# A change to a kernel

A Trainium2 kernel in raw Bass. Each change is traced through the code before it is run; then its result is given, and at the end why.

## The inputs

From the reference program:

~~~python
kernel_name = 'mk_cond_seq_d2_seqx_r8_4e81e3'
~~~

The reference program's inputs, by name, type and shape:

~~~text
x: float32 [2, 512, 144]
cond_1152: float32 [2, 144]
L0_cond_w_adaln: float32 [144, 864]
L0_cond_b_adaln: float32 [864]
L0_cond_w_qkv: float32 [144, 432]
L0_cond_b_qkv: float32 [432]
L0_cond_w_proj: float32 [144, 144]
L0_cond_b_proj: float32 [144]
L0_cond_w_gate: float32 [144, 4]
L0_cond_w1: float32 [4, 144, 576]
L0_cond_b1: float32 [4, 576]
L0_cond_w2: float32 [4, 576, 144]
L0_cond_b2: float32 [4, 144]
L1_cond_w_qkv: float32 [144, 432]
L1_cond_b_qkv: float32 [432]
L1_cond_w_proj: float32 [144, 144]
L1_cond_b_proj: float32 [144]
L1_cond_w_fc1: float32 [144, 576]
L1_cond_b_fc1: float32 [576]
L1_cond_w_fc2: float32 [576, 144]
L1_cond_b_fc2: float32 [144]
L1_cond_w_ada: float32 [144, 864]
L1_cond_b_ada: float32 [864]
~~~

## The kernel

This version passes the check below. Parts that the changes do not touch are left out, as marked.

~~~python
from contextlib import ExitStack
import concourse.bass as bass
from concourse import mybir
F32 = mybir.dt.float32
BF16 = mybir.dt.bfloat16
I32 = mybir.dt.int32
ALU = mybir.AluOpType
ACT = mybir.ActivationFunctionType
AX = mybir.AxisListType
P = 128
B, N, C = 2, 512, 144
NT = N // P
NH, HD = 16, 9
NP = NH // 2
CR = C - P
E, HID = 4, 4 * C
CH = E * HID // P
E2 = E // 2
CHH = CH // 2
CH1 = -(-HID // P)
L = 2
EPS = 1e-6
SCALE = HD ** -0.5
PARTS = 3
PAIRS = 6
PROWS = PAIRS * HD
MPARTS = 2
SROWS = PROWS + MPARTS
HALF = 64
QRUNS = ((0, 0, 3), (1, 3, 2), (2, 5, 1))
KRUNS = ((0, 3), (3, 2), (5, 1))
G = 4
HG = NH // G
OW = 32
LEAD = 14
STACK = {0: ((0, 2), (16, 1), (32, 0)), 1: ((49, 1), (65, 0)), 2: ((82, 0),)}
BIAS_ROWS = (48, 81, 98)
ROWS = 99
MASK1, MASK2 = 49, 82
WCOLS = {}
# ... lines 41 to 45 left out
WN = _at
UNITS = NP * NT
GU = 2 * NT
def attention(first, last, after, done=0):
    s = []
    total = UNITS * last + UNITS
    unit = [UNITS * first + done]
    def maximum():
        u = unit[0]
        if u >= total:
            return []
        unit[0] += 1
        out = [("max", u)]
        if u % GU == 0 and u > UNITS * first:
            out += [("msplit", u // GU - 1, 0)]
        if u % GU == 1 and u > UNITS * first + 1:
            out += [("msplit", u // GU - 1, 1), ("mturn", u // GU - 1)]
        if u == total - 1:
            out += [("msplit", u // GU, 0), ("msplit", u // GU, 1), ("mturn", u // GU)]
        return out
    while unit[0] < UNITS * first + LEAD:
        s += maximum()
    before = None
    for n in range(first, last + 1):
        for g in range(HG):
            for k in range(NT):
                s += [("slot", n, g, k, 0)] + maximum() + [("slot", n, g, k, 1)] + maximum()
                if before is not None:
                    s += [("sum",) + before]
                    if before[2] == NT - 1:
                        s += [("ocopy",) + before[:2]]
                    if before[2] == 0 and before[:2] != (first, 0):
                        prev = HG * before[0] + before[1] - 1
                        s += [("oturn", prev // HG, prev % HG)]
                before = (n, g, k)
                s += after.get((n, g, k), [])
    s += [("sum",) + before, ("ocopy",) + before[:2], ("oturn",) + before[:2]]
    return s
def qkv(l, b):
    return [("qk", l, b, c) for c in (2, 0, 1)] + [("v", l, b, k) for k in range(NT // 2)]
def moe(b, tail):
    s = [("fc1", b, 0, 0, CHH)]
    s += [("fc2", b, e, j) for e in range(E2) for j in range(2)]
    s += [("fc1", b, 1, 0, CHH)]
    s += [("fc2", b, E2 + e, j) for e in range(E2) for j in range(2)]
    return s + tail
def schedule():
    s = [("ada", 0, 0), ("ln", 0, 0, 0), ("ada", 0, 1), ("ada", 0, 2), ("turn", 0, 0, "qkv"), ("ln", 0, 1, 0)]
    s += qkv(0, 0) + [("turn", 0, 1, "qkv"), ("ada", 1, 0), ("ada", 1, 1)] + qkv(0, 1) + [("ada", 1, 2)]
    after = {(1, 0, 3): [("osplit", 0, 0)], (1, 1, 0): [("turn", 0, 0, "proj")],
             (1, 1, 2): [("proj", 0, 0), ("ln", 0, 0, 1)],
             (1, 3, 0): [("turn", 0, 0, "mlp")], (1, 3, 1): [("gate", 0)]}
    s += attention(0, 1, after)
    s += [("osplit", 0, 1), ("turn", 0, 1, "proj"), ("proj", 0, 1), ("ln", 0, 1, 1)]
    s += moe(0, [("addmoe", 0)])
    s += [("turn", 0, 1, "mlp"), ("gate", 1), ("ln", 1, 0, 0)]
    m1 = moe(1, [("addmoe", 1)])
    s += m1[:3] + [("turn", 1, 0, "qkv")] + m1[3:5] + qkv(1, 0) + m1[5:]
    s += [("ln", 1, 1, 0)]
    after = {(2, 0, 3): [("turn", 1, 1, "qkv")], (2, 1, 0): [("qk", 1, 1, 2)], (2, 1, 1): [("qk", 1, 1, 0)],
             (2, 1, 2): [("qk", 1, 1, 1)], (2, 1, 3): [("v", 1, 1, 0)], (2, 2, 0): [("v", 1, 1, 1)],
             (3, 0, 3): [("osplit", 1, 0)], (3, 1, 0): [("turn", 1, 0, "proj")],
             (3, 1, 2): [("proj", 1, 0), ("ln", 1, 0, 1)],
             (3, 3, 0): [("turn", 1, 0, "mlp")]}
    s += attention(2, 3, after)
    s += [("osplit", 1, 1), ("mlp1", 0, 0, 1), ("turn", 1, 1, "proj"), ("proj", 1, 1), ("ln", 1, 1, 1),
          ("mlp1", 0, 1, CH1), ("mlp2", 0, 0), ("mlp2", 0, 1), ("turn", 1, 1, "mlp"),
          ("mlp1", 1, 0, CH1), ("mlp2", 1, 0), ("mlp2", 1, 1)]
    return s
SCHED = schedule()
LATE0, LATE1 = 10, 6
PIECES = (((0, 2), (2, NP)), ((0, 4), (4, NP)), ((0, 2), (2, NP)), ((0, 4), (4, NP)))
LOADS = 8
def banks_used(stage):
    kind = stage[0]
# ... lines 121 to 124 left out
    if kind in ("qk", "v", "mturn"):
        return 0, 1
    if kind in ("fc1", "mlp1"):
        return 0, stage[-1] - stage[-2]
    if kind == "slot":
        return 0, 2
    if kind in ("max", "oturn", "proj", "gate", "fc2", "mlp2"):
        return 1, 0
    return 0, 0
S_AT, T_AT = [0], [0]
# ... lines 135 to 138 left out
WHERE = {_stage: _i for _i, _stage in enumerate(SCHED)}
assert len(WHERE) == len(SCHED)
def t_end(*stage):
    return T_AT[WHERE[stage] + 1]
def s_end(*stage):
    return S_AT[WHERE[stage] + 1]
def scores_ended(n):
    return t_end("slot", n, HG - 1, NT - 1, 1)
def hidden_parts(e):
    lo, parts = (e % E2) * HID, []
    while lo < (e % E2 + 1) * HID:
        hi = min((lo // P + 1) * P, (e % E2 + 1) * HID)
        parts.append((lo // P, lo % P, lo % P + hi - lo))
        lo = hi
    return parts
def hidden_made(i, c):
    for j in range(i - 1, -1, -1):
        if SCHED[j][0] in ("fc1", "mlp1") and SCHED[j][-2] <= c < SCHED[j][-1]:
            return T_AT[j] + c - SCHED[j][-2] + 1
def build(nc, t, out):
    ctx = ExitStack()
    with ctx:
        def sb(name, shape, dt=F32):
            return ctx.enter_context(nc.sbuf_tensor(name, shape, dt))
        def sem(name):
            return ctx.enter_context(nc.semaphore(name))
        S_BANKS = [ctx.enter_context(nc.psum_tensor(f"sbank{i}", [P, 2, 512], F32)) for i in range(2)]
        T_BANKS = [ctx.enter_context(nc.psum_tensor(f"tbank{i}", [P, 512], F32)) for i in range(3)]
        O_BANK = ctx.enter_context(nc.psum_tensor("obank", [P, 512], F32))
        NS, NTB = len(S_BANKS), len(T_BANKS)
        qk_dram = nc.dram_tensor("qk_parts", (B * L, 2, PROWS, NH, N), BF16, kind="Internal").ap()
        mod_dram = nc.dram_tensor("modulation", (L, 3, B, 2, C), F32, kind="Internal").ap()
        ident = sb("ident", [P, P])
# ... lines 172 to 175 left out
        before = sb("before", [P, E, E])
# ... lines 177 to 179 left out
        wproj = [sb(f"wproj{l}", [P, C]) for l in range(L)]
# ... lines 181 to 206 left out
        Qs = [sb(f"Qs{b}", [P, NP, N], BF16) for b in range(B)]
        Ks = [sb(f"Ks{b}", [P, NP, N], BF16) for b in range(B)]
        Va = [sb(f"Va{b}", [P, NT, NH, OW]) for b in range(B)]
        probs = sb("prob", [P, 2, G, N])
        oT = sb("oT", [P, 2, N])
        nmax = sb("nmax", [P, 2, 2, GU])
        mpart = sb("mpart", [P, 2, 2, MPARTS, GU], BF16)
        mT = sb("mT", [2 * MPARTS * GU, 2, P], BF16)
        rec = [sb(f"rec{i}", [P, NT, G]) for i in range(2)]
        big = sb("big", [P, CHH * N])
        hmid = big[:, :].rearrange("p (c n) -> p c n", n=N)
# ... lines 218 to 225 left out
        lg = sb("lg", [P, NT, E])
# ... lines 227 to 233 left out
        attn = sb("attn", [P, NT, C])
# ... lines 235 to 243 left out
        s_full, s_free = sem("s_full"), sem("s_free")
# ... lines 245 to 254 left out
        qk_split = sem("qk_split")
        qk_out = [sem(f"qk_out{n}") for n in range(B * L)]
        qk_in = [[sem(f"qk_in{n}_{i}") for i in range(len(PIECES[n]))] for n in range(B * L)]
        m_first = sem("m_first")
        m_split = sem("m_split")
        m_in = [sem(f"m_in{i}") for i in range(4)]
        p_used = sem("p_used")
        o_copied = sem("o_copied")
        x_ready = sem("x_ready")
# ... lines 264 to 270 left out
        def _(sp):
            def row(v):
                return v.rearrange("(a n) -> a n", a=1)
# ... lines 274 to 304 left out
            for i, stage in enumerate(SCHED):
# ... lines 306 to 339 left out
                if stage[0] == "slot" and stage[4] == 0 and late:
                    if not waited[0]:
                        sp.wait_ge(mod_out, 16 * (3 * L - 1))
                        waited[0] = True
                    done, place, source = late.pop(0)
                    sp.dma_start(place, source).then_inc(done, 16)
                if stage[0] == "mturn":
# ... lines 347 to 349 left out
                    for par in range(2):
                        r = HALF * par + PROWS
                        sp.dma_start(Qs[b][r:r + MPARTS, hp:hp + 2, :],
                                     mT[MPARTS * GU * par:MPARTS * GU * (par + 1), m % 2, :]).then_inc(m_in[m % 4], 16)
        @block.gpsimd
        def _(pool):
            G_ = nc.gpsimd
# ... lines 357 to 360 left out
            def load_raw(name):
                done = ld_raw[name != "qkv0"]
                w, bias = sources[name]
                a, n = WCOLS[name]
                for rows in STACK.values():
                    lo, k = rows[0][0], len(rows)
                    if name == "w1":
                        for e in range(E):
                            src = t[w][e, P:C, :].unsqueeze(0).to_broadcast([k, CR, HID])
                            pool.dma_start(wraw[lo:lo + k * CR, a + e * HID:a + (e + 1) * HID], src).then_inc(done, 16)
                    else:
                        src = t[w][P:C, :].unsqueeze(0).to_broadcast([k, CR, n])
                        pool.dma_start(wraw[lo:lo + k * CR, a:a + n], src).then_inc(done, 16)
                for r in BIAS_ROWS:
                    if bias is not None:
                        src = t[bias].rearrange("e h -> (e h)") if name == "w1" else t[bias]
                        pool.dma_start(wraw[r:r + 1, a:a + n], src.rearrange("(o n) -> o n", o=1)).then_inc(done, 16)
            step = [0]
            def link(ins):
                step[0] += 1
                ins.then_inc(pool_step, 1)
                pool.wait_ge(pool_step, step[0])
            def split_weights(a, n):
                raw, stk = wraw[:, a:a + n], wstk[:, a:a + n]
                link(G_.tensor_copy(stk, raw))
                link(G_.tensor_scalar(stk, stk, mask1[0:ROWS, 0:1], 0.0, ALU.mult, ALU.add))
                link(G_.tensor_tensor(raw, raw, stk, ALU.add))
                link(G_.tensor_copy(stk, raw))
                link(G_.tensor_scalar(stk, stk, mask2[0:ROWS, 0:1], 0.0, ALU.mult, ALU.add))
                return G_.tensor_tensor(stk, raw, stk, ALU.add)
# ... lines 391 to 403 left out
            G_.affine_select(out=before[:, :, :], in_=before[:, :, :], compare_op=ALU.is_gt, fill=0.0, base=0,
                             pattern=[[1, E], [-1, E]], channel_multiplier=0).then_inc(c_ready, 1)
            pool.wait_ge(c_ready, 1)
            pool.wait_ge(ld_raw[0], 16 * 6)
            split_weights(*WCOLS["qkv0"]).then_inc(w_split, 1)
            pool.wait_ge(w_split, 1)
            for name in sources:
                if name != "qkv0":
                    load_raw(name)
            pool.wait_ge(ld_raw[1], 16 * (5 * 3 + 3 * E + 5 * 3))
            pool.wait_ge(qk_split, 3)
            for name, last in (("proj0", "gate"), ("w1", "w1"), ("qkv1", "fc1")):
                a = WCOLS[name][0]
                split_weights(a, sum(WCOLS[last]) - a).then_inc(w_split, 1)
        @block.vector
        def _(dve):
            V = nc.vector
            step = [0]
            def signal(ins):
                step[0] += 1
                ins.then_inc(dve_step, 1)
                return step[0]
            def link(ins):
                dve.wait_ge(dve_step, signal(ins))
            def take(at):
                dve.wait_ge(s_full, at + 1)
                return S_BANKS[at % NS]
            turned = {b: [s for s in SCHED if s[0] == "turn" and s[2] == b] for b in range(B)}
            prepared = [0, 0]
            def natural_free(b):
                if prepared[b]:
                    dve.wait_ge(t_full, t_end(*turned[b][prepared[b] - 1]))
                prepared[b] += 1
# ... lines 437 to 455 left out
            def heads_innermost(l):
                a = WCOLS[f"qkv{l}"][0]
                for src, dst in ((wqkv[l][:, :], wqk[l][:, :]), (wstk[:, a:a + 3 * C], wqk_stk[l][:, :])):
                    for w in range(2):
                        heads = src[:, w * C:(w + 1) * C].rearrange("p (i a d) -> p d a i", a=2, d=HD)
                        for par in range(2):
                            to = dst[:, w * P:(w + 1) * P].rearrange("p (d a i) -> p d a i", a=2, i=NP)
                            V.tensor_copy(to[:, :, par], heads[:, 0:HD - 1, par])
                        lo = 2 * P + w * NH
                        ins = V.tensor_copy(dst[:, lo:lo + NH].rearrange("p (a i) -> p a i", a=2),
                                            heads[:, HD - 1])
                ins.then_inc(w_ready, 1)
# ... lines 468 to 480 left out
                def centre(tiles):
                    for k in tiles:
                        ins = V.scalar_tensor_tensor(hN[b][:, k, :], x[:, b, k, :], mv[:, b, k, 0:1],
                                                     mod[l][:, b, scale, :], ALU.subtract, ALU.mult)
                    return ins
# ... lines 486 to 524 left out
            def advance():
                while beside:
                    if next(beside[0], "ended") != "ended":
                        return
                    beside.pop(0)
            def finish():
                while beside:
                    advance()
            def gate_rows(l, b, gate):
                return mod[l][:, b, gate, :].unsqueeze(1).to_broadcast([P, NT, C])
            def split_chunk(c, copied):
                rows = (P, P, 2 * NH)[c]
                f, q = qkf[0:rows, c, :], qkp[0:rows, c, :, :]
                dve.wait_ge(t_free, copied)
                done = signal(V.tensor_tensor(f, f, q[:, 0, :], ALU.subtract))
                yield
                dve.wait_ge(dve_step, done)
                done = signal(V.tensor_copy(q[:, 1, :], f))
                yield
                dve.wait_ge(dve_step, done)
                V.tensor_tensor(q[:, 2, :], f, q[:, 1, :], ALU.subtract).then_inc(qk_split, 1)
# ... lines 546 to 558 left out
            def add_gated(l, b):
                done = signal(V.tensor_tensor(y[b][:, :, :], y[b][:, :, :], gate_rows(l, b, 5), ALU.mult))
                yield
                dve.wait_ge(dve_step, done)
                ins = V.tensor_tensor(x[:, b], x[:, b], y[b][:, :, :], ALU.add)
                if l:
                    ins.then_inc(x_ready, 1)
                    return
                done = signal(ins)
                yield
                dve.wait_ge(dve_step, done)
# ... lines 570 to 580 left out
            for i, stage in enumerate(SCHED):
# ... lines 582 to 620 left out
                elif kind == "proj":
                    _, l, b = stage
                    finish()
                    dve.wait_ge(mod_in[l][1], 16)
                    bank = take(s_at)
                    V.tensor_tensor(attn[:, :, :].rearrange("p (i t) c -> p i t c", i=2),
                                    bank[:, :, 0:2 * C].rearrange("p i (t c) -> p i t c", t=2),
                                    gate_rows(l, b, 2).rearrange("p (i t) c -> p i t c", i=2),
                                    ALU.mult).then_inc(s_free, 1)
                    dve.wait_ge(s_free, s_at + 1)
                    link(V.tensor_tensor(x[:, b], x[:, b], attn[:, :, :], ALU.add))
                elif kind == "gate":
                    b = stage[1]
                    bank = take(s_at)
                    V.tensor_copy(lg[:, :, :], bank[:, 0, 0:NT * E].rearrange("p (t e) -> p t e", e=E))\
                        .then_inc(s_free, 1)
                    dve.wait_ge(s_free, s_at + 1)
                    me = lg[:, :, :].unsqueeze(3).to_broadcast([P, NT, E, E])
                    other = lg[:, :, :].unsqueeze(2).to_broadcast([P, NT, E, E])
# ... lines 640 to 652 left out
                    V.tensor_tensor(cw[b][:, :, :], gex[:, :, :], gsum[:, :].unsqueeze(2).to_broadcast([P, NT, E]),
                                    ALU.mult).then_inc(cw_ready, 1)
                    beside.append(bias_of_experts(b))
                elif kind == "fc1":
# ... lines 657 to 661 left out
                elif kind == "fc2":
# ... lines 663 to 665 left out
                    elif j == 0:
                        dve.wait_ge(s_free, s_at)
                    bank = take(s_at)
                    for k in range(2):
                        ins = V.scalar_tensor_tensor(y[b][:, 2 * j + k, :], bank[:, k, 0:C],
                                                     cw[b][:, 2 * j + k, e:e + 1], y[b][:, 2 * j + k, :],
                                                     ALU.mult, ALU.add)
                    ins.then_inc(s_free, 1)
                    for _ in range(6):
                        advance()
                elif kind == "addmoe":
                    b = stage[1]
                    dve.wait_ge(s_free, s_at)
                    beside.append(add_gated(0, b))
                    finish()
                elif kind == "mlp2":
                    _, b, j = stage
                    tiles = slice(2 * j, 2 * j + 2)
                    bank = take(s_at)
                    V.tensor_tensor(y[b][:, tiles, :], bank[:, :, 0:C],
                                    bfc2[:, :].unsqueeze(1).to_broadcast([P, 2, C]), ALU.add).then_inc(s_free, 1)
                    dve.wait_ge(s_free, s_at + 1)
                    link(V.tensor_tensor(y[b][:, tiles, :], y[b][:, tiles, :], gate_rows(1, b, 5)[:, tiles, :], ALU.mult))
                    V.tensor_tensor(x[:, b, tiles, :], x[:, b, tiles, :], y[b][:, tiles, :], ALU.add)\
# ... lines 690 to 692 left out
                elif kind == "max":
                    u = stage[1]
                    m, j = u // GU, u % GU
                    if j == 0 and m >= 2:
                        dve.wait_ge(m_split, m - 1)
                    bank = take(s_at)
                    V.tensor_reduce(nmax[:, m % 2, :, j:j + 1], bank[:, :, :], AX.X, ALU.max,
                                    negate=True).then_inc(s_free, 1)
                    advance()
                elif kind == "msplit":
                    _, m, second = stage
                    if second:
                        dve.wait_ge(m_first, m + 1)
                        V.tensor_tensor(mpart[:, m % 2, :, 1, :], nmax[:, m % 2, :, :], mpart[:, m % 2, :, 0, :],
                                        ALU.subtract).then_inc(m_split, 1)
                    else:
                        if m >= 2:
                            dve.wait_ge(t_full, t_end("mturn", m - 2))
                        dve.wait_ge(s_free, s_end("max", GU * m + GU - 1))
                        V.tensor_copy(mpart[:, m % 2, :, 0, :], nmax[:, m % 2, :, :]).then_inc(m_first, 1)
                elif kind == "oturn":
                    _, n, g = stage
                    b = n % B
                    o = take(s_at)[:, 0, :].rearrange("p (t g w) -> p t g w", t=NT, g=G)
                    of = rec[g % 2][:, :, :]
                    link(V.reciprocal(of, o[:, :, :, HD]))
                    dst = oN[b][:, :, g * G * HD:(g + 1) * G * HD].rearrange("p t (g d) -> p t g d", d=HD)
                    V.tensor_tensor(dst, o[:, :, :, 0:HD], of.unsqueeze(3).to_broadcast([P, NT, G, HD]),
                                    ALU.mult).then_inc(s_free, 1)
                    if g == HG - 1:
                        dve.wait_ge(s_free, s_at + 1)
        @block.scalar
        def _(act):
            A = nc.scalar
            def take(at):
                act.wait_ge(t_full, at + 1)
                return T_BANKS[at % NTB]
            act.dma_start(cT[:, :], t["cond_1152"][:, 0:P].rearrange("b c -> c b"),
                          allow_slow_non_contiguous=True).then_inc(ld_c, 16)
            act.dma_start(cTr[:, :], t["cond_1152"][:, P:C].rearrange("b c -> c b"),
                          allow_slow_non_contiguous=True).then_inc(ld_c, 16)
            for i, stage in enumerate(SCHED):
                kind, t_at = stage[0], T_AT[i]
                if kind == "ada":
                    _, l, part = stage
                    if stage[1:] == (0, 0):
                        act.wait_ge(ld_c, 32)
                        A.activation(ex[:, :], cT[:, :], ACT.Exp, scale=-1.0).then_inc(silu_exp, 1)
                        A.activation(exr[:, :], cTr[:, :], ACT.Exp, scale=-1.0).then_inc(silu_exp, 1)
# ... lines 742 to 760 left out
                elif kind == "qk":
# ... lines 762 to 767 left out
                    A.activation(qkf[0:rows, c, :], bank[0:rows, :], ACT.Copy)
                    A.activation(qkp[0:rows, c, 0, :], bank[0:rows, :], ACT.Copy).then_inc(t_free, 1)
                elif kind == "v":
                    _, l, b, k = stage
                    n = B * l + b
                    if n < B:
                        act.wait_ge(v_ready[n], 1)
                    else:
                        act.wait_ge(p_used, NT * HG * (n - 1))
                    bank = take(t_at)
                    A.activation(Va[b][:, 2 * k:2 * k + 2, :, 0:HD],
                                 bank[:, 0:2 * C].rearrange("p (t h d) -> p t h d", t=2, d=HD),
                                 ACT.Copy).then_inc(t_free, 1)
                elif kind == "gate":
                    b = stage[1]
                    act.wait_ge(logit_ready, b + 1)
                    if b:
                        act.wait_ge(cw_ready, b)
                    A.activation(gex[:, :, :], lg[:, :, :], ACT.Exp).then_inc(gate_exp, 1)
                elif kind in ("fc1", "mlp1"):
                    lo, hi = stage[-2:]
                    prev = [j for j in range(i) if SCHED[j][0] in ("fc2", "mlp2")]
                    if prev and lo == 0:
                        act.wait_ge(s_full, S_AT[prev[-1] + 1])
                    if kind == "fc1" and stage[1:] == (0, 0, 0, CHH):
                        act.wait_ge(w_split, 4)
                    for c in range(lo, hi):
                        rows = P if kind == "fc1" else min(P, HID - c * P)
                        bank = take(t_at + c - lo)
                        A.activation(hmid[0:rows, c, :], bank[0:rows, :], ACT.Gelu_apprx_tanh).then_inc(t_free, 1)
                elif kind == "slot":
                    _, n, g, k, half = stage
                    done = NT * (HG * n + g) + k
                    if done >= 2 and half == 0:
                        act.wait_ge(p_used, done - 1)
                    for j in range(2):
                        bank = take(t_at + j)
                        A.activation(probs[:, k % 2, 2 * half + j, :], bank[:, :], ACT.Exp, scale=SCALE)\
                            .then_inc(t_free, 1)
                elif kind == "mturn":
                    m = stage[1]
                    if m >= 2:
                        act.wait_ge(m_in[(m - 2) % 4], 32 * ((m - 2) // 4 + 1))
                    bank = take(t_at)
                    A.activation(mT[:, m % 2, :], bank[0:2 * MPARTS * GU, 0:P // 2].bitcast(BF16), ACT.Copy)\
                        .then_inc(t_free, 1)
                elif kind == "ocopy":
                    _, n, g = stage
                    gn = HG * n + g
                    act.wait_ge(p_used, NT * (gn + 1))
                    if gn >= 2:
                        act.wait_ge(s_full, s_end("oturn", (gn - 2) // HG, (gn - 2) % HG))
                    A.activation(oT[:, gn % 2, :], O_BANK[:, :], ACT.Copy).then_inc(o_copied, 1)
            stores = [(s[1], s[2]) for s in SCHED if s[0] == "mlp2"]
            for at, (b, j) in enumerate(stores):
                tiles = slice(2 * j, 2 * j + 2)
                act.wait_ge(x_ready, at + 1)
                act.dma_start(out[b].rearrange("(t p) c -> p t c", p=P)[:, tiles, :],
                              x[:, b, tiles, :]).then_inc(stored, 16)
            act.wait_ge(stored, 16 * len(stores))
        @block.tensor
        def _(pe):
            M = nc.tensor
            turns = [0, 0]
            def fill_s(at):
                if at >= NS:
                    pe.wait_ge(s_free, at - NS + 1)
                return S_BANKS[at % NS]
            def fill_t(at):
                if at >= NTB:
                    pe.wait_ge(t_free, at - NTB + 1)
                return T_BANKS[at % NTB]
            def stacked(name, lo, hi):
                a, _ = WCOLS[name]
                return wstk[:, a + lo:a + hi]
            for i, stage in enumerate(SCHED):
# ... lines 844 to 873 left out
                elif kind == "qk":
# ... lines 875 to 882 left out
                    M.matmul(bank[0:cols, :], wqk_stk[l][:, lo:lo + cols], s[:, :],
                             start=False, stop=True).then_inc(t_full, 1)
                elif kind == "v":
                    _, l, b, k2 = stage
                    h, s = hT["a", b], hS["a", b]
                    pe.wait_ge(*((ld_qkv, 16) if l == 0 else (ld_w[1], 16 * LATE1)))
                    bank = fill_t(t_at)
                    for k in range(2):
# ... lines 891 to 896 left out
                elif kind == "proj":
                    _, l, b = stage
                    h, s = hT["a", b], hS["a", b]
                    pe.wait_ge(t_free, t_end("turn", l, b, "proj"))
                    pe.wait_ge(w_split, 2 if l == 0 else 4)
                    pe.wait_ge(ld_w[l], 16 * (LATE1 if l else LATE0))
                    bank = fill_s(s_at)
                    for k in range(NT):
                        at, to = slice(k * P, (k + 1) * P), bank[:, k // 2, k % 2 * C:(k % 2 + 1) * C]
                        M.matmul(to, h[:, at], wproj[l][:, :], start=True, stop=False)
                        ins = M.matmul(to, s[:, at], stacked(f"proj{l}", 0, C), start=False, stop=True)
                    ins.then_inc(s_full, 1)
                elif kind == "gate":
                    b = stage[1]
                    h, s = hT["b", b], hS["b", b]
                    pe.wait_ge(t_free, t_end("turn", 0, b, "mlp"))
                    bank = fill_s(s_at)
                    for k in range(NT):
                        at, to = slice(k * P, (k + 1) * P), bank[:, 0, k * E:(k + 1) * E]
                        M.matmul(to, h[:, at], wgate[:, :], start=True, stop=False)
                        ins = M.matmul(to, s[:, at], stacked("gate", 0, E), start=False, stop=True)
                    ins.then_inc(s_full, 1)
                elif kind in ("fc1", "mlp1"):
                    b = stage[1]
                    h, s = hT["b", b], hS["b", b]
                    name, w, base = ("w1", w1, CHH * stage[2]) if kind == "fc1" else ("fc1", wfc1, 0)
                    first, last = stage[-2:]
                    pe.wait_ge(w_split, 3 if kind == "fc1" else 4)
                    pe.wait_ge(t_free, t_end("turn", 0 if kind == "fc1" else 1, b, "mlp"))
                    for c in range(first, last):
                        rows = P if kind == "fc1" else min(P, HID - c * P)
# ... lines 928 to 932 left out
                elif kind in ("fc2", "mlp2"):
# ... lines 934 to 939 left out
                    for k in range(2):
                        at = slice((2 * j + k) * P, (2 * j + k + 1) * P)
                        for c, lo, hi in parts:
                            if k == 0:
                                pe.wait_ge(t_free, hidden_made(i, c))
                            if kind == "fc2":
                                chunk = CHH * (stage[2] // E2) + c
                                w = w2[lo:hi, chunk * C:(chunk + 1) * C]
                            else:
                                w = wfc2[lo:hi, c, :]
                            ins = M.matmul(bank[:, k, 0:C], hmid[lo:hi, c, at], w,
                                           start=(c == parts[0][0]), stop=(c == parts[-1][0]))
                    ins.then_inc(s_full, 1)
                elif kind == "max":
                    u = stage[1]
                    n, hp, k = u // UNITS, u % UNITS // NT, u % NT
                    b, at = n % B, slice(k * P, (k + 1) * P)
                    for piece, (lo, _) in enumerate(PIECES[n]):
                        if k == 0 and hp == lo:
                            pe.wait_ge(qk_in[n][piece], 16 * LOADS)
                    bank = fill_s(s_at)
                    for par in range(2):
                        rows = slice(HALF * par, HALF * par + PROWS)
                        ins = M.matmul(bank[:, par, :], Qs[b][rows, hp, at], Ks[b][rows, hp, :], start=True, stop=True)
                    ins.then_inc(s_full, 1)
                elif kind == "mturn":
                    m = stage[1]
                    pe.wait_ge(m_split, m + 1)
                    view = fill_t(t_at)[0:2 * MPARTS * GU, 0:P // 2].bitcast(BF16)
                    M.transpose(view, mpart[:, m % 2].rearrange("p a i u -> p (a i u)"), identb[:, :])\
                        .then_inc(t_full, 1)
                elif kind == "slot":
                    _, n, g, k, half = stage
                    b, hp, at = n % B, 2 * g + half, slice(k * P, (k + 1) * P)
                    if k == 0 and half == 0:
                        m = HG * n + g
                        pe.wait_ge(m_in[m % 4], 32 * (m // 4 + 1))
                    for par in range(2):
                        rows = slice(HALF * par, HALF * par + SROWS)
                        bank = fill_t(t_at + par)
                        M.matmul(bank[:, :], Ks[b][rows, hp, at], Qs[b][rows, hp, :],
                                 start=True, stop=True).then_inc(t_full, 1)
                elif kind == "sum":
                    _, n, g, k = stage
                    b, gn = n % B, HG * n + g
                    if k == 0 and gn:
                        pe.wait_ge(o_copied, gn)
                    pe.wait_ge(t_free, t_end("slot", n, g, k, 1))
                    for j in range(G):
                        ins = M.matmul(O_BANK[OW * j:OW * (j + 1), :], Va[b][:, k, G * g + j, :],
# ... lines 990 to 992 left out
                elif kind == "oturn":
                    _, n, g = stage
                    gn = HG * n + g
                    pe.wait_ge(o_copied, gn + 1)
                    bank = fill_s(s_at)
                    for q in range(NT):
                        ins = M.transpose(bank[:, 0, q * P:(q + 1) * P], oT[:, gn % 2, q * P:(q + 1) * P], ident[:, :])
                    ins.then_inc(s_full, 1)
def kernel(**inputs):
    import numpy as _np
    import concourse.bacc as _bacc
    from concourse import mybir as _mybir
    from concourse.bass_utils import run_bass_kernel_spmd as _run
    nc = _bacc.Bacc("TRN2", target_bir_lowering=False, num_devices=1)
    arrays, args = {}, {}
    for name, value in inputs.items():
        a = _np.ascontiguousarray(value)
        arrays[f"in_{name}_dram"] = a
        args[name] = nc.dram_tensor(f"in_{name}_dram", a.shape, _mybir.dt.from_np(a.dtype),
                                    kind="ExternalInput").ap()
    out = nc.dram_tensor("out_0_dram", (B, N, C), F32, kind="ExternalOutput").ap()
    build(nc, args, out)
    r = _run(nc, [arrays], core_ids=[0])
    return r.results[0]["out_0_dram"]
~~~

## The check

Each version is built for the chip and then run in the instruction-level simulator with its race detector on. The run must end, and the outputs must be finite and agree with the reference within bounds. A version can fail by a data race, a semaphore race, a deadlock, NaN or inf, wrong values, a read of memory that it has not written, or a refusal by the build. The simulator fills memory that was never written with NaN and refuses most reads of bytes that still belong to an earlier tile.

## Change 1, to the kernel above

~~~diff
--- before.py
+++ after.py
@@ -46,72 +46,108 @@
 WN = _at
 UNITS = NP * NT
 GU = 2 * NT
-def attention(first, last, after, done=0):
-    s = []
-    total = UNITS * last + UNITS
-    unit = [UNITS * first + done]
-    def maximum():
-        u = unit[0]
-        if u >= total:
-            return []
-        unit[0] += 1
-        out = [("max", u)]
-        if u % GU == 0 and u > UNITS * first:
-            out += [("msplit", u // GU - 1, 0)]
-        if u % GU == 1 and u > UNITS * first + 1:
-            out += [("msplit", u // GU - 1, 1), ("mturn", u // GU - 1)]
-        if u == total - 1:
-            out += [("msplit", u // GU, 0), ("msplit", u // GU, 1), ("mturn", u // GU)]
-        return out
-    while unit[0] < UNITS * first + LEAD:
-        s += maximum()
-    before = None
-    for n in range(first, last + 1):
-        for g in range(HG):
-            for k in range(NT):
-                s += [("slot", n, g, k, 0)] + maximum() + [("slot", n, g, k, 1)] + maximum()
-                if before is not None:
-                    s += [("sum",) + before]
-                    if before[2] == NT - 1:
-                        s += [("ocopy",) + before[:2]]
-                    if before[2] == 0 and before[:2] != (first, 0):
-                        prev = HG * before[0] + before[1] - 1
-                        s += [("oturn", prev // HG, prev % HG)]
-                before = (n, g, k)
-                s += after.get((n, g, k), [])
-    s += [("sum",) + before, ("ocopy",) + before[:2], ("oturn",) + before[:2]]
-    return s
-def qkv(l, b):
-    return [("qk", l, b, c) for c in (2, 0, 1)] + [("v", l, b, k) for k in range(NT // 2)]
-def moe(b, tail):
-    s = [("fc1", b, 0, 0, CHH)]
-    s += [("fc2", b, e, j) for e in range(E2) for j in range(2)]
-    s += [("fc1", b, 1, 0, CHH)]
-    s += [("fc2", b, E2 + e, j) for e in range(E2) for j in range(2)]
-    return s + tail
+SLOTS = [(g, k) for g in range(HG) for k in range(NT)]
+def qk(l, b):
+    return [("qk", l, b, c) for c in (2, 0, 1)]
+def v(l, b):
+    return [("v", l, b, k) for k in range(NT // 2)]
+class Order:
+    def __init__(self):
+        self.s = []
+        self.unit = 0
+        self.behind = []
+        self.pending = None
+    def add(self, *stages):
+        self.s += stages
+    def maxima(self, count):
+        for _ in range(count):
+            u = self.unit
+            self.unit += 1
+            self.add(("max", u))
+            self.turn_maxima()
+            if u % GU == GU - 1:
+                m = u // GU
+                self.behind = [[("msplit", m, 0)], [("msplit", m, 1), ("mturn", m)]]
+    def turn_maxima(self):
+        if self.behind:
+            self.add(*self.behind.pop(0))
+    def slot(self, n, i, units=0):
+        g, k = SLOTS[i]
+        for half in range(2):
+            self.add(("slot", n, g, k, half))
+            self.turn_maxima()
+            self.maxima(units // 2)
+        self.sums()
+        self.pending = (n, g, k)
+    def sums(self):
+        if self.pending is None:
+            return
+        n, g, k = self.pending
+        self.pending = None
+        self.add(("sum", n, g, k))
+        if k == NT - 1:
+            self.add(("ocopy", n, g))
+        if k == 0 and g:
+            self.add(("oturn", n, g - 1))
+    def sums_end(self, n):
+        self.sums()
+        self.add(("oturn", n, HG - 1))
+def fc1(b, half, lo, hi):
+    return ("fc1", b, half, lo, hi)
+def fc2(b, e, j):
+    return ("fc2", b, e, j)
 def schedule():
-    s = [("ada", 0, 0), ("ln", 0, 0, 0), ("ada", 0, 1), ("ada", 0, 2), ("turn", 0, 0, "qkv"), ("ln", 0, 1, 0)]
-    s += qkv(0, 0) + [("turn", 0, 1, "qkv"), ("ada", 1, 0), ("ada", 1, 1)] + qkv(0, 1) + [("ada", 1, 2)]
-    after = {(1, 0, 3): [("osplit", 0, 0)], (1, 1, 0): [("turn", 0, 0, "proj")],
-             (1, 1, 2): [("proj", 0, 0), ("ln", 0, 0, 1)],
-             (1, 3, 0): [("turn", 0, 0, "mlp")], (1, 3, 1): [("gate", 0)]}
-    s += attention(0, 1, after)
-    s += [("osplit", 0, 1), ("turn", 0, 1, "proj"), ("proj", 0, 1), ("ln", 0, 1, 1)]
-    s += moe(0, [("addmoe", 0)])
-    s += [("turn", 0, 1, "mlp"), ("gate", 1), ("ln", 1, 0, 0)]
-    m1 = moe(1, [("addmoe", 1)])
-    s += m1[:3] + [("turn", 1, 0, "qkv")] + m1[3:5] + qkv(1, 0) + m1[5:]
-    s += [("ln", 1, 1, 0)]
-    after = {(2, 0, 3): [("turn", 1, 1, "qkv")], (2, 1, 0): [("qk", 1, 1, 2)], (2, 1, 1): [("qk", 1, 1, 0)],
-             (2, 1, 2): [("qk", 1, 1, 1)], (2, 1, 3): [("v", 1, 1, 0)], (2, 2, 0): [("v", 1, 1, 1)],
-             (3, 0, 3): [("osplit", 1, 0)], (3, 1, 0): [("turn", 1, 0, "proj")],
-             (3, 1, 2): [("proj", 1, 0), ("ln", 1, 0, 1)],
-             (3, 3, 0): [("turn", 1, 0, "mlp")]}
-    s += attention(2, 3, after)
-    s += [("osplit", 1, 1), ("mlp1", 0, 0, 1), ("turn", 1, 1, "proj"), ("proj", 1, 1), ("ln", 1, 1, 1),
-          ("mlp1", 0, 1, CH1), ("mlp2", 0, 0), ("mlp2", 0, 1), ("turn", 1, 1, "mlp"),
-          ("mlp1", 1, 0, CH1), ("mlp2", 1, 0), ("mlp2", 1, 1)]
-    return s
+    o = Order()
+    o.add(("ada", 0, 0), ("ln", 0, 0, 0), ("ada", 0, 1), ("ada", 0, 2), ("turn", 0, 0, "qkv"))
+    o.add(*qk(0, 0), *v(0, 0), ("ln", 0, 1, 0), ("turn", 0, 1, "qkv"), ("ada", 1, 0), ("ada", 1, 1))
+    o.add(*qk(0, 1), *v(0, 1), ("ada", 1, 2))
+    o.maxima(LEAD)
+    for i in range(16):
+        o.slot(0, i, 2)
+    beside = {1: [("osplit", 0, 0)], 2: [("turn", 0, 0, "proj")], 3: [("proj", 0, 0), ("ln", 0, 0, 1)],
+              6: [("turn", 0, 0, "mlp")], 7: [("gate", 0)], 8: [fc1(0, 0, 0, 5)], 9: [fc1(0, 0, 5, CHH)],
+              10: [fc2(0, 0, 0)], 11: [fc2(0, 0, 1)], 12: [fc2(0, 1, 0)], 13: [fc1(0, 1, 0, 4)],
+              14: [fc2(0, 1, 1)], 15: [fc1(0, 1, 4, CHH)]}
+    for i in range(16):
+        o.slot(1, i, 2 if o.unit < 2 * UNITS else 0)
+        if i == 0:
+            o.add(("oturn", 0, HG - 1))
+        o.add(*beside.get(i, []))
+    o.add(fc2(0, 2, 0))
+    o.sums_end(1)
+    o.add(fc2(0, 2, 1), ("osplit", 0, 1), ("turn", 0, 1, "proj"), fc2(0, 3, 0), ("proj", 0, 1), ("ln", 0, 1, 1),
+          fc2(0, 3, 1), ("addmoe", 0), ("turn", 0, 1, "mlp"), ("ln", 1, 0, 0), ("gate", 1))
+    o.add(fc1(1, 0, 0, 5), ("turn", 1, 0, "qkv"), *qk(1, 0), fc1(1, 0, 5, CHH), *v(1, 0))
+    o.add(fc2(1, 0, 0), fc2(1, 0, 1), fc2(1, 1, 0))
+    for stage in (fc1(1, 1, 0, 4), fc2(1, 1, 1), fc1(1, 1, 4, CHH)):
+        o.maxima(4)
+        o.add(stage)
+    o.maxima(2)
+    o.add(fc2(1, 2, 0))
+    beside = {0: [fc2(1, 2, 1)], 1: [fc2(1, 3, 0)], 2: [fc2(1, 3, 1), ("addmoe", 1), ("ln", 1, 1, 0)],
+              7: [("turn", 1, 1, "qkv")], 9: [("qk", 1, 1, 2)], 10: [("qk", 1, 1, 0)], 11: [("qk", 1, 1, 1)],
+              12: [("v", 1, 1, 0)], 13: [("v", 1, 1, 1)]}
+    for i in range(16):
+        o.slot(2, i, 2 if o.unit < 3 * UNITS else 0)
+        o.add(*beside.get(i, []))
+    o.sums_end(2)
+    o.maxima(2)
+    o.add(("osplit", 1, 0))
+    o.maxima(2)
+    o.add(("turn", 1, 0, "proj"))
+    o.maxima(2)
+    o.add(("proj", 1, 0), ("ln", 1, 0, 1))
+    o.maxima(LEAD - 6)
+    beside = {1: [("turn", 1, 0, "mlp")], 3: [("mlp1", 0, 0, 3)], 5: [("mlp1", 0, 3, CH1)], 7: [("mlp2", 0, 0)],
+              9: [("mlp2", 0, 1)]}
+    for i in range(16):
+        o.slot(3, i, 2 if o.unit < 4 * UNITS else 0)
+        o.add(*beside.get(i, []))
+    o.sums_end(3)
+    o.add(("osplit", 1, 1), ("turn", 1, 1, "proj"), ("proj", 1, 1), ("ln", 1, 1, 1), ("turn", 1, 1, "mlp"),
+          ("mlp1", 1, 0, CH1), ("mlp2", 1, 0), ("mlp2", 1, 1))
+    assert o.unit == 4 * UNITS
+    return o.s
 SCHED = schedule()
 LATE0, LATE1 = 10, 6
 PIECES = (((0, 2), (2, NP)), ((0, 4), (4, NP)), ((0, 2), (2, NP)), ((0, 4), (4, NP)))
@@ -128,7 +164,9 @@
         return 0, stage[-1] - stage[-2]
     if kind == "slot":
         return 0, 2
-    if kind in ("max", "oturn", "proj", "gate", "fc2", "mlp2"):
+    if kind in ("max", "proj"):
+        return 2, 0
+    if kind in ("oturn", "gate", "fc2", "mlp2"):
         return 1, 0
     return 0, 0
 S_AT, T_AT = [0], [0]
@@ -155,6 +193,11 @@
     for j in range(i - 1, -1, -1):
         if SCHED[j][0] in ("fc1", "mlp1") and SCHED[j][-2] <= c < SCHED[j][-1]:
             return T_AT[j] + c - SCHED[j][-2] + 1
+def hidden_read(i, c):
+    for j in range(i - 1, -1, -1):
+        stage = SCHED[j]
+        if stage[0] == "mlp2" and c < CH1 or stage[0] == "fc2" and c in [p[0] for p in hidden_parts(stage[2])]:
+            return S_AT[j + 1]
 def build(nc, t, out):
     ctx = ExitStack()
     with ctx:
@@ -162,8 +205,8 @@
             return ctx.enter_context(nc.sbuf_tensor(name, shape, dt))
         def sem(name):
             return ctx.enter_context(nc.semaphore(name))
-        S_BANKS = [ctx.enter_context(nc.psum_tensor(f"sbank{i}", [P, 2, 512], F32)) for i in range(2)]
-        T_BANKS = [ctx.enter_context(nc.psum_tensor(f"tbank{i}", [P, 512], F32)) for i in range(3)]
+        S_BANKS = [ctx.enter_context(nc.psum_tensor(f"sbank{i}", [P, 512], F32)) for i in range(3)]
+        T_BANKS = [ctx.enter_context(nc.psum_tensor(f"tbank{i}", [P, 512], F32)) for i in range(4)]
         O_BANK = ctx.enter_context(nc.psum_tensor("obank", [P, 512], F32))
         NS, NTB = len(S_BANKS), len(T_BANKS)
         qk_dram = nc.dram_tensor("qk_parts", (B * L, 2, PROWS, NH, N), BF16, kind="Internal").ap()
@@ -257,7 +300,7 @@
         qk_in = [[sem(f"qk_in{n}_{i}") for i in range(len(PIECES[n]))] for n in range(B * L)]
         m_first = sem("m_first")
         m_split = sem("m_split")
-        m_in = [sem(f"m_in{i}") for i in range(4)]
+        m_in = [sem(f"m_in{i}") for i in range(2 * HG)]
         p_used = sem("p_used")
         o_copied = sem("o_copied")
         x_ready = sem("x_ready")
@@ -350,7 +393,7 @@
                     for par in range(2):
                         r = HALF * par + PROWS
                         sp.dma_start(Qs[b][r:r + MPARTS, hp:hp + 2, :],
-                                     mT[MPARTS * GU * par:MPARTS * GU * (par + 1), m % 2, :]).then_inc(m_in[m % 4], 16)
+                                     mT[MPARTS * GU * par:MPARTS * GU * (par + 1), m % 2, :]).then_inc(m_in[m % len(m_in)], 16)
         @block.gpsimd
         def _(pool):
             G_ = nc.gpsimd
@@ -411,7 +454,7 @@
                 if name != "qkv0":
                     load_raw(name)
             pool.wait_ge(ld_raw[1], 16 * (5 * 3 + 3 * E + 5 * 3))
-            pool.wait_ge(qk_split, 3)
+            pool.wait_ge(qk_split, 6)
             for name, last in (("proj0", "gate"), ("w1", "w1"), ("qkv1", "fc1")):
                 a = WCOLS[name][0]
                 split_weights(a, sum(WCOLS[last]) - a).then_inc(w_split, 1)
@@ -622,17 +665,16 @@
                     _, l, b = stage
                     finish()
                     dve.wait_ge(mod_in[l][1], 16)
-                    bank = take(s_at)
-                    V.tensor_tensor(attn[:, :, :].rearrange("p (i t) c -> p i t c", i=2),
-                                    bank[:, :, 0:2 * C].rearrange("p i (t c) -> p i t c", t=2),
-                                    gate_rows(l, b, 2).rearrange("p (i t) c -> p i t c", i=2),
-                                    ALU.mult).then_inc(s_free, 1)
-                    dve.wait_ge(s_free, s_at + 1)
+                    for i2 in range(2):
+                        bank, tiles = take(s_at + i2), slice(2 * i2, 2 * i2 + 2)
+                        V.tensor_tensor(attn[:, tiles, :], bank[:, 0:2 * C].rearrange("p (t c) -> p t c", t=2),
+                                        gate_rows(l, b, 2)[:, tiles, :], ALU.mult).then_inc(s_free, 1)
+                    dve.wait_ge(s_free, s_at + 2)
                     link(V.tensor_tensor(x[:, b], x[:, b], attn[:, :, :], ALU.add))
                 elif kind == "gate":
                     b = stage[1]
                     bank = take(s_at)
-                    V.tensor_copy(lg[:, :, :], bank[:, 0, 0:NT * E].rearrange("p (t e) -> p t e", e=E))\
+                    V.tensor_copy(lg[:, :, :], bank[:, 0:NT * E].rearrange("p (t e) -> p t e", e=E))\
                         .then_inc(s_free, 1)
                     dve.wait_ge(s_free, s_at + 1)
                     me = lg[:, :, :].unsqueeze(3).to_broadcast([P, NT, E, E])
@@ -667,7 +709,7 @@
                         dve.wait_ge(s_free, s_at)
                     bank = take(s_at)
                     for k in range(2):
-                        ins = V.scalar_tensor_tensor(y[b][:, 2 * j + k, :], bank[:, k, 0:C],
+                        ins = V.scalar_tensor_tensor(y[b][:, 2 * j + k, :], bank[:, k * C:(k + 1) * C],
                                                      cw[b][:, 2 * j + k, e:e + 1], y[b][:, 2 * j + k, :],
                                                      ALU.mult, ALU.add)
                     ins.then_inc(s_free, 1)
@@ -682,7 +724,7 @@
                     _, b, j = stage
                     tiles = slice(2 * j, 2 * j + 2)
                     bank = take(s_at)
-                    V.tensor_tensor(y[b][:, tiles, :], bank[:, :, 0:C],
+                    V.tensor_tensor(y[b][:, tiles, :], bank[:, 0:2 * C].rearrange("p (t c) -> p t c", t=2),
                                     bfc2[:, :].unsqueeze(1).to_broadcast([P, 2, C]), ALU.add).then_inc(s_free, 1)
                     dve.wait_ge(s_free, s_at + 1)
                     link(V.tensor_tensor(y[b][:, tiles, :], y[b][:, tiles, :], gate_rows(1, b, 5)[:, tiles, :], ALU.mult))
@@ -695,10 +737,14 @@
                     m, j = u // GU, u % GU
                     if j == 0 and m >= 2:
                         dve.wait_ge(m_split, m - 1)
-                    bank = take(s_at)
-                    V.tensor_reduce(nmax[:, m % 2, :, j:j + 1], bank[:, :, :], AX.X, ALU.max,
-                                    negate=True).then_inc(s_free, 1)
+                    for par in range(2):
+                        bank = take(s_at + par)
+                        V.tensor_reduce(nmax[:, m % 2, par, j:j + 1], bank[:, :], AX.X, ALU.max,
+                                        negate=True).then_inc(s_free, 1)
                     advance()
+                elif kind == "sum":
+                    for _ in range(2):
+                        advance()
                 elif kind == "msplit":
                     _, m, second = stage
                     if second:
@@ -713,7 +759,7 @@
                 elif kind == "oturn":
                     _, n, g = stage
                     b = n % B
-                    o = take(s_at)[:, 0, :].rearrange("p (t g w) -> p t g w", t=NT, g=G)
+                    o = take(s_at)[:, :].rearrange("p (t g w) -> p t g w", t=NT, g=G)
                     of = rec[g % 2][:, :, :]
                     link(V.reciprocal(of, o[:, :, :, HD]))
                     dst = oN[b][:, :, g * G * HD:(g + 1) * G * HD].rearrange("p t (g d) -> p t g d", d=HD)
@@ -786,13 +832,12 @@
                     A.activation(gex[:, :, :], lg[:, :, :], ACT.Exp).then_inc(gate_exp, 1)
                 elif kind in ("fc1", "mlp1"):
                     lo, hi = stage[-2:]
-                    prev = [j for j in range(i) if SCHED[j][0] in ("fc2", "mlp2")]
-                    if prev and lo == 0:
-                        act.wait_ge(s_full, S_AT[prev[-1] + 1])
-                    if kind == "fc1" and stage[1:] == (0, 0, 0, CHH):
+                    if kind == "fc1" and stage[1:4] == (0, 0, 0):
                         act.wait_ge(w_split, 4)
                     for c in range(lo, hi):
                         rows = P if kind == "fc1" else min(P, HID - c * P)
+                        if hidden_read(i, c):
+                            act.wait_ge(s_full, hidden_read(i, c))
                         bank = take(t_at + c - lo)
                         A.activation(hmid[0:rows, c, :], bank[0:rows, :], ACT.Gelu_apprx_tanh).then_inc(t_free, 1)
                 elif kind == "slot":
@@ -807,7 +852,7 @@
                 elif kind == "mturn":
                     m = stage[1]
                     if m >= 2:
-                        act.wait_ge(m_in[(m - 2) % 4], 32 * ((m - 2) // 4 + 1))
+                        act.wait_ge(m_in[(m - 2) % len(m_in)], 32 * ((m - 2) // len(m_in) + 1))
                     bank = take(t_at)
                     A.activation(mT[:, m % 2, :], bank[0:2 * MPARTS * GU, 0:P // 2].bitcast(BF16), ACT.Copy)\
                         .then_inc(t_free, 1)
@@ -900,19 +945,21 @@
                     pe.wait_ge(t_free, t_end("turn", l, b, "proj"))
                     pe.wait_ge(w_split, 2 if l == 0 else 4)
                     pe.wait_ge(ld_w[l], 16 * (LATE1 if l else LATE0))
-                    bank = fill_s(s_at)
-                    for k in range(NT):
-                        at, to = slice(k * P, (k + 1) * P), bank[:, k // 2, k % 2 * C:(k % 2 + 1) * C]
-                        M.matmul(to, h[:, at], wproj[l][:, :], start=True, stop=False)
-                        ins = M.matmul(to, s[:, at], stacked(f"proj{l}", 0, C), start=False, stop=True)
-                    ins.then_inc(s_full, 1)
+                    for i2 in range(2):
+                        bank = fill_s(s_at + i2)
+                        for k in range(2):
+                            at = slice((2 * i2 + k) * P, (2 * i2 + k + 1) * P)
+                            to = bank[:, k * C:(k + 1) * C]
+                            M.matmul(to, h[:, at], wproj[l][:, :], start=True, stop=False)
+                            ins = M.matmul(to, s[:, at], stacked(f"proj{l}", 0, C), start=False, stop=True)
+                        ins.then_inc(s_full, 1)
                 elif kind == "gate":
                     b = stage[1]
                     h, s = hT["b", b], hS["b", b]
                     pe.wait_ge(t_free, t_end("turn", 0, b, "mlp"))
                     bank = fill_s(s_at)
                     for k in range(NT):
-                        at, to = slice(k * P, (k + 1) * P), bank[:, 0, k * E:(k + 1) * E]
+                        at, to = slice(k * P, (k + 1) * P), bank[:, k * E:(k + 1) * E]
                         M.matmul(to, h[:, at], wgate[:, :], start=True, stop=False)
                         ins = M.matmul(to, s[:, at], stacked("gate", 0, E), start=False, stop=True)
                     ins.then_inc(s_full, 1)
@@ -947,7 +994,7 @@
                                 w = w2[lo:hi, chunk * C:(chunk + 1) * C]
                             else:
                                 w = wfc2[lo:hi, c, :]
-                            ins = M.matmul(bank[:, k, 0:C], hmid[lo:hi, c, at], w,
+                            ins = M.matmul(bank[:, k * C:(k + 1) * C], hmid[lo:hi, c, at], w,
                                            start=(c == parts[0][0]), stop=(c == parts[-1][0]))
                     ins.then_inc(s_full, 1)
                 elif kind == "max":
@@ -957,11 +1004,11 @@
                     for piece, (lo, _) in enumerate(PIECES[n]):
                         if k == 0 and hp == lo:
                             pe.wait_ge(qk_in[n][piece], 16 * LOADS)
-                    bank = fill_s(s_at)
                     for par in range(2):
                         rows = slice(HALF * par, HALF * par + PROWS)
-                        ins = M.matmul(bank[:, par, :], Qs[b][rows, hp, at], Ks[b][rows, hp, :], start=True, stop=True)
-                    ins.then_inc(s_full, 1)
+                        bank = fill_s(s_at + par)
+                        M.matmul(bank[:, :], Qs[b][rows, hp, at], Ks[b][rows, hp, :],
+                                 start=True, stop=True).then_inc(s_full, 1)
                 elif kind == "mturn":
                     m = stage[1]
                     pe.wait_ge(m_split, m + 1)
@@ -973,7 +1020,7 @@
                     b, hp, at = n % B, 2 * g + half, slice(k * P, (k + 1) * P)
                     if k == 0 and half == 0:
                         m = HG * n + g
-                        pe.wait_ge(m_in[m % 4], 32 * (m // 4 + 1))
+                        pe.wait_ge(m_in[m % len(m_in)], 32 * (m // len(m_in) + 1))
                     for par in range(2):
                         rows = slice(HALF * par, HALF * par + SROWS)
                         bank = fill_t(t_at + par)
@@ -996,7 +1043,7 @@
                     pe.wait_ge(o_copied, gn + 1)
                     bank = fill_s(s_at)
                     for q in range(NT):
-                        ins = M.transpose(bank[:, 0, q * P:(q + 1) * P], oT[:, gn % 2, q * P:(q + 1) * P], ident[:, :])
+                        ins = M.transpose(bank[:, q * P:(q + 1) * P], oT[:, gn % 2, q * P:(q + 1) * P], ident[:, :])
                     ins.then_inc(s_full, 1)
 def kernel(**inputs):
     import numpy as _np
~~~

### Trace

1. Hunks in order.
- `attention`, `qkv` and `moe` give way to the class `Order` and a new `schedule`. Stage order and fc1 chunk ranges change.
- `banks_used`: `max` and `proj` take 2 S banks.
- `hidden_read` is new.
- `S_BANKS` becomes 3 of [P,512], `T_BANKS` becomes 4.
- `m_in` has 8 semaphores, and its users follow `len(m_in)`.
- gpsimd waits `qk_split` 6.
- DVE: `proj`, `gate`, `fc2`, `mlp2`, `max` and `oturn` are reindexed, and `sum` calls `advance()` twice.
- ACT: fc1/mlp1 wait per chunk.
- PE: `proj`, `gate`, `fc2`, `max`, `slot` and `oturn` are reindexed.

2. PSUM space. Three S banks, four T banks and one O bank make 8 banks of 2 KiB, which is exactly what exists. Every printed S user indexes the 2-D shape. Partly left out: `banks_used`, bias_of_experts, norm, split_stack. The verdict does not rest on them.

3. Do the maxima count out? UNITS = 32, GU = 8, LEAD = 14. The lead gives 14 and n=0 adds 32, making 46. In n=1 slots 0..8 add 18, reaching 64. The expert block adds 4+4+4+2 = 14, reaching 78. In n=2 slots 0..8 reach 96. Then 2+2+2+8 gives 110, and n=3 slots 0..8 reach 128. `assert o.unit == 4 * UNITS` holds.

4. Is each mturn before its slot?
- First: m=0 closes at u=7, `msplit 0` follows max 8, and `mturn 0` follows max 9, before slot 0.
- Middle: u=63 comes at n=1 slot 8 half 1. The two `behind` entries go out at slot 9, and m=7 is needed at slot 12.
- u=71 lies in the expert block, with its mturn after max 73, before slot(2,0).
- Last: u=127 at n=3 slot 8, m=15 needed at slot 12.
- `behind` is replaced only every 8 maxima, after two pops.

5. nmax and mpart reuse. max with j=0 waits `m_split` >= m-1, raised by the second msplit of m-2. The first msplit waits `s_end("max", GU*m+GU-1)`, which now counts both banks, so both `par` columns are complete. mpart waits for t_full of mturn m-2. The new output `nmax[:, m % 2, par, j:j+1]` is [P,1] from [P,512], a legal free-axis reduction.

6. S ring. PE fills `s_at + par` after `s_free >= at-2`. DVE takes the same numbers and increments once per bank. For `max`, two fills meet two takes. For `proj`, i2 = 0,1 on both sides, and DVE waits `s_at + 2` before reading attn. `oturn`, `gate`, `fc2` and `mlp2` use one each. Increments match banks_used.

7. Does sharing one bank between two tiles break accumulation? In fc2, k=0 runs its whole chain into columns 0..143 and then k=1 starts at 144..287. The Trainium skill's PSUM page says a first matmul clears bits over the bank, not data. The k=0 chain has ended, so its sums stand. proj alternates start and stop per tile, and each pair ends before the next. DVE reads only after `s_full`, raised by the last matmul, so no engine collides in the bank.

8. Hidden chunks. Even experts read chunks 0..4, odd ones 4..8.
- `fc1(0,1,0,4)` writes 0..3 while `fc2(0,1,1)` is still to come; that one reads 4..8 of the first half, untouched. `hidden_read` for 0..3 gives `fc2(0,0,1)`.
- `fc1(0,1,4,9)` follows `fc2(0,1,1)`, and hidden_read names it for 4..8; chunk 4's even reader is earlier on PE.
- `fc1(1,0,0,5)`: 0..3 wait for `fc2(0,2,1)`, chunk 4 for `fc2(0,3,1)`.
- mlp1(0,0,3): chunks 0..2 wait for `fc2(1,2,1)`. mlp1(0,3,5): chunk 3 waits for the same, chunk 4 for `fc2(1,3,1)`. For mlp1(1,...) the latest is mlp2(0,1).
- On PE, `hidden_made` picks the latest producer. For `fc2(0,1,1)`, chunk 4 resolves to fc1(0,0,0,5), because the later call stops at 4.

The gate `stage[1:4] == (0, 0, 0)` matches the first fc1, so `w_split` 4 is still awaited before the first hmid write.

9. y read after write on DVE. `fc2(0,1,1)` reads tiles written by `fc2(0,0,1)`; `fc2(0,1,0)`, with j=0, waited `s_free >= s_at`, which covers it. `fc2(0,2,1)` is covered by the wait at `fc2(0,2,0)`. `fc2(0,3,1)` is covered by `fc2(0,3,0)`, even with turn and osplit between.

10. Attention output. `oturn(0,3)` is added after slot(1,0), whose `sums()` emits sum and ocopy (0,3), so its `o_copied` 4 comes earlier. ocopy(1,0), gn=4, waits for oturn of gn 2, already placed. `sums_end` places oturn(n,3) after ocopy(n,3), and osplit follows in every case. The probs ring keeps `done` running 0..63.

11. Va and Q/K reuse. v(1,0) waits p_used 16, all sums of n=0. v(1,1) waits 32, all sums of n=1, which end before n=2 slots. qk(1,0) follows all n=0 and n=1 slots. The SP waits for the reloads are left out, but the schedule supplies earlier stages for them.

12. m_in. Each semaphore gets 32 per mturn, for m and m+8. mturn m+8 on ACT follows its wait for mturn m+6, and the slot for m has passed on PE before mturn m+8's transpose. ACT waits 32 for m-2 = 0..7 and 64 for 8..13, so no threshold can be met by mixed increments.

13. Can gpsimd wait forever on `qk_split` 6? qk(0,0) and qk(0,1) give six splits, all before any stage needing w_split 2. PE needs w_split 2 at n=1 slot 3, ACT needs 4 at slot 8. The DVE generators advance through 14 lead maxima plus two per slot, against 3 chunks of 3 steps.

14. Do DVE generators starve where maxima stop? qk(1,1) falls at n=2 slots 9..11, with no maxima left in n=2. The new `sum` branch gives 2 advances for each sum at slots 10..15, and one more sum in `sums_end`: 14 against 9 steps, before max 96 needs qk_in[3]. ln(1,1,0) after slot 2 gets 10 maxima and 5 sums, 20 advances, before its turn at slot 7. ln(0,0,1) gets 12. The tight place is osplit(0,1), turn, then fc2(0,3,0): if osplit were deferred, DVE would block in `take`. Its lines are left out. The earlier schedule had ln(1,0,1) at n=3 slot 6 and its turn at slot 12 with only four maxima between, so some unprinted code must complete work at such points; this does not prove the osplit case.

15. Late loads. 16 of them go out at the first 16 slots, and proj(0,0) comes at slot 20 with `ld_w[0]` awaited. Stores follow mlp2 order (0,0),(0,1),(1,0),(1,1), which is unchanged.

16. No printed line yields a fault. The riskiest access is the partial overwrite of hmid by `fc1(0,1,0,4)` around pending fc2 reads, closed by `act.wait_ge(s_full, hidden_read(i, c))`. What remains is a possible stall or scratch overlap in unprinted osplit, norm or buffer lines. The forecast is a pass.

Verdict before the run: it passes the check (chance of passing: 77 in 100).

### Result

The version passed the check. It also gave the right result on a Trainium2 chip.

## Why change 1 passed

A near version deadlocked:

~~~text
DeadlockException: Deadlock detected!
simulate(): machine quiescent with 13 timeline(s) still parked — deadlock:
  Core 0: PE waits for SP, SP waits for DVE, DVE waits for PE.
  Core 0: PE is stuck at I-4577 (EventSemaphore, just before kernel.py:1024): m_in3 (Sem152) is 32 and must be >= 64. SP I-237 (DMACopy, kernel.py:395) would add 16, but comes 9 instructions after I-226, where SP is stuck; 1 more instruction would add to it.
  Core 0: SP is stuck at I-226 (DMACopy, kernel.py:364): qk_split (Sem134) is 9 and must be >= 10. DVE I-1551 (TensorTensor, kernel.py:588) would add 1, but comes 7 instructions after I-1537, where DVE is stuck; 2 more instructions would add to it.
~~~

From that version to this one:

~~~diff
--- before.py
+++ after.py
@@ -126,6 +126,6 @@
     o.add(fc2(1, 2, 0))
     beside = {0: [fc2(1, 2, 1)], 1: [fc2(1, 3, 0)], 2: [fc2(1, 3, 1), ("addmoe", 1), ("ln", 1, 1, 0)],
-              6: [("turn", 1, 1, "qkv")], 7: [("qk", 1, 1, 2)], 8: [("qk", 1, 1, 0)], 9: [("qk", 1, 1, 1)],
-              10: [("v", 1, 1, 0)], 11: [("v", 1, 1, 1)]}
+              7: [("turn", 1, 1, "qkv")], 9: [("qk", 1, 1, 2)], 10: [("qk", 1, 1, 0)], 11: [("qk", 1, 1, 1)],
+              12: [("v", 1, 1, 0)], 13: [("v", 1, 1, 1)]}
     for i in range(16):
         o.slot(2, i, 2 if o.unit < 3 * UNITS else 0)
@@ -743,4 +743,7 @@
                                         negate=True).then_inc(s_free, 1)
                     advance()
+                elif kind == "sum":
+                    for _ in range(2):
+                        advance()
                 elif kind == "msplit":
                     _, m, second = stage
~~~

The easiest place to break is progress of the DVE side work once maxima run out. `split_chunk` takes three resumptions per chunk, and only the third increments `qk_split`. In n=2 the units run from 78 to 96, so the last `max` stands at slot 8. The near version resumed the work at `max` and `fc2` but not at `sum`, and placed `("qk", 1, 1, 2)` after slot 7, leaving only the two maxima of slot 8.

The message fits. `qk_split` stayed at 9 where SP needed 10. SP's mturn DMA stood behind that DMA. PE needed `m_in3` at 64, which is m=11, read at slot 12 of n=2. DVE waited for PE, likely in the `take` of an `oturn`.

Here two things hold. `mturn` 11 is emitted in slot 9, before the qk stage that now follows slot 9, so its DMA no longer queues behind an unfinished split. And `elif kind == "sum":` with two `advance()` calls gives 7 sums, 14 resumptions, against 9 steps. Without them DVE would reach max 96 with splits undone, while PE waits there for `qk_in[3]` (follows from the code, not run alone). The rule comes from the code: each queue runs in program order, and a generator moves only where `advance` or `finish` is called.

The trace in hindsight. The forecast was right. Step 14 decided it: it saw that no maxima remain at slots 9..11 and counted 14 advances against 9 steps before max 96, which recounts correctly. Step 4 placed mturns 0, 7, 8 and 15 before their slots but did not test m=11 against the qk DMAs in SP's queue, where the near version stuck. Step 16 named the hmid overwrite as riskiest; the near run points to the side work instead. The pass settles the doubt over `osplit(0,1)` in step 14 and the possible stall or overlap in step 16. Steps 11, 14 and 15 rested partly on left-out SP, osplit and late-load lines.

To carry over. When a schedule change moves producer stages past the stages that resume a deferred generator, count the resumptions left before the first wait that needs its last increment, and check which DMAs queue behind the one that waits for it.
